# A change to a kernel

A Trainium2 kernel in Tile. Each change is traced through the code before it is run; then its result is given, and at the end why.

## The inputs

From the reference program:

~~~python
kernel_name = 'mk_gnn_resnorm_d2_gnn_r32_e14e48'
~~~

The reference program's inputs, by name, type and shape:

~~~text
x: float32 [3125, 64]
src: int32 [100000]
dst: int32 [100000]
edge_attr_3: float32 [100000, 3]
edge_weight1: float32 [100000, 1]
L0_gnn_Wi: float32 [128, 64]
L0_gnn_bi: float32 [128]
L0_gnn_Wq: float32 [4, 128, 128]
L0_gnn_bq: float32 [4, 128]
L0_gnn_Wk: float32 [4, 128, 128]
L0_gnn_bk: float32 [4, 128]
L0_gnn_Wv: float32 [4, 128, 128]
L0_gnn_bv: float32 [4, 128]
L0_gnn_Ws: float32 [4, 128, 128]
L0_gnn_bs: float32 [4, 128]
L0_gnn_Wbeta: float32 [4, 1, 384]
L0_gnn_ln_g: float32 [4, 128]
L0_gnn_ln_b: float32 [4, 128]
L0_gnn_W1: float32 [4, 512, 128]
L0_gnn_b1: float32 [4, 512]
L0_gnn_W2: float32 [4, 128, 512]
L0_gnn_b2: float32 [4, 128]
L0_gnn_Wo: float32 [64, 128]
L0_gnn_bo: float32 [64]
L1_gnn_mw1: float32 [144, 128]
L1_gnn_mb1: float32 [128]
L1_gnn_mw2: float32 [128, 64]
L1_gnn_mb2: float32 [64]
L1_gnn_uw1: float32 [128, 64]
L1_gnn_ub1: float32 [64]
L1_gnn_uw2: float32 [64, 64]
L1_gnn_ub2: float32 [64]
L1_gnn_ln_g: float32 [64]
L1_gnn_ln_b: float32 [64]
~~~

## The kernel

This version passes the check below. Parts that the changes do not touch are left out, as marked.

~~~python
from contextlib import ExitStack
import concourse.bass as bass
import concourse.tile as tile
from concourse import mybir
from concourse.masks import make_identity
from concourse._compat import with_exitstack
F32 = mybir.dt.float32
BF16 = mybir.dt.bfloat16
I32 = mybir.dt.int32
AF = mybir.ActivationFunctionType
ALU = mybir.AluOpType
AX = mybir.AxisListType
ET = mybir.EngineType
# ... lines 14 to 17 left out
NT = (N + P - 1) // P
# ... lines 19 to 43 left out
DT = 4
# ... lines 45 to 74 left out
def counting_sort(tc, k, dst, dst_c, src_c, w_c, ed_d):
    nc = tc.nc
    with tc.tile_pool(name="sort", bufs=1) as one, tc.tile_pool(name="sortw", bufs=3) as work, \
            tc.tile_pool(name="sortd", bufs=1, space=DRAM) as dram, \
            tc.tile_pool(name="sortp", bufs=1, space=PSUM) as ps1, \
            tc.tile_pool(name="sortq", bufs=4, space=PSUM) as ps4:
# ... lines 81 to 138 left out
        before = one.tile([EP, EP], F32, name="before")
# ... lines 140 to 168 left out
            slot = work.tile([EP, GC], I32, name="slot")
# ... lines 170 to 177 left out
def order_edges(tc, k, edges, dst, dst_c, src_c, w_c, dram):
    nc = tc.nc
    ed_d = dram.tile([ER, 3 * P], I32, name="ed_d")
    with tc.tile_pool(name="order", bufs=1) as one, \
            tc.tile_pool(name="orderp", bufs=1, space=PSUM) as ps:
# ... lines 183 to 199 left out
def sort_edges(tc, k, ed_d, keep, dram, keep2):
    nc = tc.nc
    tg = keep.tile([1, NCP // IC], I32, name="tg")
    src_i = keep.tile([P, NCP], I32, name="src_i")
    dloc = keep.tile([P, NCP], F32, name="dloc")
# ... lines 205 to 208 left out
    goes_on = keep.tile([1, NBAT], F32, name="goes_on")
# ... lines 210 to 216 left out
    with tc.tile_pool(name="sort2", bufs=1) as one, tc.tile_pool(name="sort2w", bufs=2) as work, \
            tc.tile_pool(name="sort2p", bufs=2, space=PSUM) as ps, \
            tc.tile_pool(name="sort2q", bufs=1, space=PSUM) as ps1:
# ... lines 220 to 246 left out
        node = one.tile([T1, IS], F32, name="node")
        nc.vector.tensor_copy(node, edge[:, :, 1])
        before = one.tile([T1, 1], F32, name="before")
        nc.vector.tensor_scalar(node, node, low_b[:T1], None, op0=ALU.is_lt, op1=ALU.add,
                                accum_out=before)
        nc.vector.scalar_tensor_tensor(before, at_f, float(IS), before, op0=ALU.mult, op1=ALU.add)
# ... lines 253 to 391 left out
        n_bad = keep.tile([1, 1], I32, name="n_bad")
# ... lines 393 to 417 left out
        begins = one.tile([P, nb, IS + 1], BF16, name="begins")
# ... lines 419 to 429 left out
        chain = one.tile([1, NBAT, 2, IB + 1], BF16, name="chain")
# ... lines 431 to 455 left out
class Maxima:
    def __init__(self, tc, k, s, keep, ps, work):
        self.tc, self.k, self.s, self.ps, self.work = tc, k, s, ps, work
        nc = tc.nc
        self.rows = [keep.tile([1, HEADS, IB + 1], F32, name=f"rows{i}") for i in range(2)]
        nc.vector.memset(self.rows[0], -BIG)
        self.into = [keep.tile([1, IB, HEADS], F32, name=f"into{i}") for i in range(2)]
# ... lines 463 to 480 left out
        nc, work = self.tc.nc, self.work
        rows, after = self.rows[n % 2], self.rows[(n + 1) % 2]
        begins = work.tile([P, IS + 1], BF16, name="begins")
        nc.sync.dma_start(begins, bcast(self.s["begins_d"][n * IB:, :],
                                        [[IS + 1, IB], [0, HEADS], [1, IS + 1]]))
        chain = work.tile([1, 2, HEADS * (IB + 1)], BF16, name="chain")
# ... lines 487 to 529 left out
            node = work.tile([1, P], F32, name="node", bufs=1)
# ... lines 531 to 553 left out
def tile_numbers(nc, tg, g, engines):
    i = g * GC // IC
    _, v = nc.values_load_multi_w_load_instructions(
        tg[0:1, i:i + TB], engines=engines, min_val=0, max_val=NT - 1,
# ... lines 558 to 561 left out
def node_rows(nc, s, g, work, bufs=2):
# ... lines 563 to 565 left out
def hot_rows(nc, k, row, work, bufs=2):
# ... lines 567 to 569 left out
def hot_cols(nc, k, s, g, work, bufs=2):
# ... lines 571 to 583 left out
def row_tile(nc, pool, row, name, bufs=None):
# ... lines 585 to 589 left out
def edge_sums(tc, k, s, a, ng, beside, early, kept, keep, work, ps, pm):
    nc = tc.nc
    acc = a["acc"]
    maxima = Maxima(tc, k, s, keep, pm, work)
# ... lines 594 to 598 left out
    def fetch(g):
        if kept == "load":
# ... lines 601 to 604 left out
    def one_hot(g):
        if kept != "load":
            hots[g] = hot_rows(nc, k, rows.pop(g), work)
        if kept == "store":
            nc.sync.dma_start(a["hrows_d"][g], hots[g])
    def columns(g):
        if kept == "load":
            cols[g] = work.tile([P, GC, P], F32, name="hcols", bufs=4)
            nc.sync.dma_start(cols[g], a["hcols_d"][g])
    def select(g):
        if g % GT == 0:
            tn["PE"] = tile_numbers(nc, s["tg"], g, [ET.PE])
# ... lines 617 to 649 left out
    def weights(g):
# ... lines 651 to 657 left out
        if kept != "load":
            cols[g] = hot_cols(nc, k, s, g, work)
        if kept == "store":
# ... lines 661 to 670 left out
    def add(g):
        n, b = divmod(g, GB)
        if g % GT == 0:
            tn["DVE"] = tile_numbers(nc, s["tg"], g, [ET.DVE])
# ... lines 675 to 685 left out
    def others(upto):
        nonlocal done
        upto = max(done, int(upto))
        for step in beside[done:upto]:
# ... lines 690 to 692 left out
    at_once = min(14, len(beside))
    per_turn = (len(beside) - at_once) / (ng + 4)
# ... lines 695 to 697 left out
    for g in turns:
# ... lines 699 to 703 left out
        if early and early[0][0] <= g:
            early.pop(0)[1]()
# ... lines 706 to 715 left out
    for _, step in early:
        step()
PAIRS = [(0, 2), (1, 3), (4, 6), (5, 7)]
NS = 4
def dense_steps(tc, k, s, a, keep, work, ps):
# ... lines 721 to 723 left out
    units = [(d, pair) for d in range(DT) for pair in PAIRS]
    live = {}
    dense = keep.tile([P, DT, HEADS, DX], F32, name="dense")
    av = ps.tile([P, len(PAIRS), P], F32, name="av", bufs=1)
    nc.vector.memset(av, 0.0)
    def scores(u, j):
        d, pair = units[u]
        c, n = chunks[j]
        if j == 0:
            live[u] = dict(mx=work.tile([P, 2, len(chunks)], F32, name="mx"), sm=[], s_ps={},
                           t_ps={}, pt={})
        mask = work.tile([P, NS * P], F32, name="mask", bufs=2)
        nc.sync.dma_start(mask[:, :n * P], s["mask_d"][d, :, c * P:(c + n) * P])
        s_ps = [ps.tile([P, NS * P], F32, name=f"d_ps{i}", bufs=1) for i in range(2)]
        for i, h in enumerate(pair):
            r = slice(h // 2 * 32, h // 2 * 32 + 32)
            nc.tensor.matmul(s_ps[i][:, :n * P], qz[r, h % 2, d * P:(d + 1) * P],
                             kt[r, c * P:(c + n) * P], start=True, stop=True)
        live[u]["s_ps"][j] = s_ps, mask
    def masked(u, j):
        n = chunks[j][1]
        s_ps, mask = live[u]["s_ps"].pop(j)
        sm = work.tile([P, 2, NS * P], F32, name="sm", bufs=9)
        live[u]["sm"].append(sm)
        for i in range(2):
            nc.vector.tensor_tensor_reduce(
                out=sm[:, i, :n * P], in0=s_ps[i][:, :n * P], in1=mask[:, :n * P], scale=1.0,
                scalar=-3.0e38, op0=ALU.add, op1=ALU.max, accum_out=live[u]["mx"][:, i, j:j + 1])
    def maxima(u):
        top = work.tile([P, 2], F32, name="dtop")
        nc.vector.tensor_reduce(top, live[u]["mx"], axis=AX.X, op=ALU.max)
        nc.vector.tensor_scalar(top, top, -1e20, -1.0 / DH ** 0.5, op0=ALU.max, op1=ALU.mult)
        live[u]["top"] = top
    def exps(u, j, i):
        n = chunks[j][1]
        sm = live[u]["sm"][j]
        nc.scalar.activation(sm[:, i, :n * P], sm[:, i, :n * P], AF.Exp,
                             scale=1.0 / DH ** 0.5, bias=live[u]["top"][:, i:i + 1])
    def turn(u, i):
        t_ps = ps.tile([P, 2, 2, P], F32, name="pt_ps", bufs=1)
        for x in range(min(2, NT - 2 * i)):
            t = 2 * i + x
            sm = live[u]["sm"][t // NS]
            for y in range(2):
                nc.tensor.transpose(t_ps[:, x, y, :], sm[:, y, t % NS * P:(t % NS + 1) * P],
                                    k.ident)
        live[u]["t_ps"][i] = t_ps
    def turned(u, i):
        n = min(2, NT - 2 * i)
        pt = work.tile([P, 2, 2, P], F32, name="pt")
        nc.scalar.copy(pt[:, :n], live[u]["t_ps"].pop(i)[:, :n])
        live[u]["pt"][i] = pt
    def weigh(u, i):
        d, pair = units[u]
        pt = live[u]["pt"].pop(i)
        for x in range(min(2, NT - 2 * i)):
            t = 2 * i + x
            for y, h in enumerate(pair):
                r = (2 * x + y) * 32
                nc.tensor.matmul(av[r:r + DX, u % len(PAIRS), :], v[:, t, h, :], pt[:, x, y, :],
                                 start=(i == 0), stop=(t + 2 >= NT))
    def result(d):
        out = work.tile([P, len(PAIRS), P], F32, name="dout", bufs=1)
        nc.scalar.copy(out, av)
        t_ps = ps.tile([P, len(PAIRS), 2, 2, 32], F32, name="pt_ps", bufs=1)
        for j in range(len(PAIRS)):
            nc.tensor.transpose(t_ps[:, j].rearrange("p x y d -> p (x y d)"), out[:, j, :],
                                k.ident)
        o = dense[:, d].rearrange("p (a y b) d -> p a b y d", a=2, b=2)
        for a_ in range(2):
            nc.scalar.copy(o[:, a_], t_ps[:, 2 * a_:2 * a_ + 2, 0, :, :DX])
            nc.vector.tensor_add(o[:, a_], o[:, a_], t_ps[:, 2 * a_:2 * a_ + 2, 1, :, :DX])
    NH = (NT + 1) // 2
    NC_ = len(chunks)
    def slot(i):
        def due(at, count, step):
            u, j = divmod(i - at, 15)
            if 0 <= u < len(units) and j < count:
                step(u, j)
        due(19, NH, weigh)
        due(0, 2 * NC_, lambda u, j: scores(u, j // 2) if j % 2 == 0 else None)
        due(18, NH, turned)
        due(15, 2 * NC_, lambda u, j: exps(u, j // 2, j % 2))
        due(17, NH, turn)
        due(1, 2 * NC_, lambda u, j: masked(u, j // 2) if j % 2 == 0 else None)
        due(14, 1, lambda u, j: maxima(u))
        due(19 + NH, 1, lambda u, j: result(units[u][0]) if u % len(PAIRS) == len(PAIRS) - 1
            else None)
        due(19 + NH, 1, lambda u, j: live.pop(u))
    return dense, [lambda i=i: slot(i) for i in range(15 * (len(units) - 1) + 20 + NH)]
def count_edges(tc, k, s, mask_d, first, minus, beside, then):
    nc = tc.nc
    cnt, iota = first
    with tc.tile_pool(name="countw", bufs=3) as work, \
            tc.tile_pool(name="countp", bufs=2, space=PSUM) as ps:
        done = 0
        ls, ws, cs, at = {}, {}, {}, {}
        def sources(i):
            j = CF - C0 + i * IC
            far = work.tile([P, IC, P], F32, name="far")
            for c in range(IC):
                nc.scalar.activation(far[:, c], iota[:, :P], AF.Square,
                                     bias=s["last"][:, 0, j + c:j + c + 1])
            ls[i] = work.tile([P, IC, P], BF16, name="hot_l")
            nc.scalar.activation(ls[i], far, AF.Relu, scale=-1.0, bias=k.ones[:, 0:1])
        def places(i):
            j = CF - C0 + i * IC
            ws[i] = work.tile([P, IC, NT * DW], BF16, name="hot_w")
            for c in range(IC):
                nc.vector.tensor_scalar(ws[i][:, c], iota, s["last"][:, 1, j + c:j + c + 1], None,
                                        op0=ALU.is_equal)
        def product(i):
            cs[i] = ps.tile([P, NT, DW], F32, name="c_ps")
            l, w = ls.pop(i), ws.pop(i)
            for c in range(IC):
                nc.tensor.matmul(cs[i].rearrange("p t w -> p (t w)"), l[:, c], w[:, c],
                                 start=(c == 0), stop=(c == IC - 1))
        def add(i):
            if i % TB == 0:
                n = min(TB, CI - i)
                j = (CF - C0) // IC + i
                _, at["v"] = nc.values_load_multi_w_load_instructions(
                    s["window"][0:1, j:j + n], engines=[ET.DVE], min_val=0, max_val=DT * P - DW,
                    skip_runtime_bounds_check_because="windows are clamped when computed")
            o = cnt[:, :, bass.ds(at["v"][i % TB], DW)]
            nc.vector.tensor_add(o, o, cs.pop(i))
        for i in range(-2, CI + 1):
            for ahead, step in ((2, sources), (1, places), (0, product), (-1, add)):
                if 0 <= i + ahead < CI:
                    step(i + ahead)
            upto = max(0, len(beside) * (i + 1) // CI)
            for step in beside[done:upto]:
                step()
            done = upto
        then()
        for d in range(DT):
            for t in range(0, NT, GC):
                n = min(GC, NT - t)
                t_ps = ps.tile([P, GC, P], F32, name="ct_ps")
                for i in range(n):
                    nc.tensor.transpose(t_ps[:, i, :], cnt[:, t + i, d * P:(d + 1) * P], k.ident)
                none = work.tile([P, GC, P], F32, name="none")
                nc.vector.tensor_scalar(none[:, :n], t_ps[:, :n], 1.0, -BIG, op0=ALU.is_lt,
                                        op1=ALU.mult)
                log = work.tile([P, GC, P], F32, name="log")
                nc.scalar.activation(log[:, :n], t_ps[:, :n], AF.Relu, bias=minus)
                nc.scalar.activation(log[:, :n], log[:, :n], AF.Ln, bias=k.ones[:, 0:1])
                nc.vector.scalar_tensor_tensor(none[:, :n], log[:, :n], DH ** 0.5, none[:, :n],
                                               op0=ALU.mult, op1=ALU.add)
                nc.sync.dma_start(mask_d[d, :, t * P:(t + n) * P],
                                  none[:, :n].rearrange("p i e -> p (i e)"))
def counters(tc, pool):
    nc = tc.nc
    cnt = pool.tile([P, NT, DT * P], F32, name="cnt")
    nc.gpsimd.memset(cnt, 0.0)
    iota_i = pool.tile([P, NT * DW], I32, name="iota_i")
    nc.gpsimd.iota(iota_i, pattern=[[1, NT * DW]], base=0, channel_multiplier=0)
    iota = pool.tile([P, NT * DW], BF16, name="iota_b")
    nc.vector.tensor_copy(iota, iota_i)
    return cnt, iota
BLOCKS = [range(t, min(t + GC, NT)) for t in range(0, NT, GC)]
def mixing(tc, l, a, work, b):
    nc = tc.nc
    tiles = BLOCKS[b]
    n = len(tiles)
    ts = slice(tiles[0], tiles[0] + n)
    out = a["acc"][:, ts, :, :DH]
    x = {}
    def small(name):
        x[name] = work.tile([P, GC], F32, name=name)[:, :n]
        return x[name]
    def wide(t):
        return t.rearrange("p t (h d) -> p t h d", d=DH)
    def load():
        for name, table in (("xr", a["xr_d"]), ("h", a["h_d"])):
            x[name] = work.tile([P, GC, HID], F32, name="mix_" + name)[:, :n]
            nc.sync.dma_start(x[name], table[:, ts, :])
    def divide():
        rden = work.tile([P, GC, HEADS], F32, name="rden")[:, :n]
        nc.vector.tensor_scalar_add(rden, a["acc"][:, ts, :, DH], 1e-16)
        nc.vector.reciprocal(rden, rden)
        o = out.rearrange("p t h d -> p (t h) d")
        nc.vector.tensor_mul(o, o, rden.rearrange("p t h -> p (t h)").unsqueeze(2).to_broadcast(
            [P, n * HEADS, DH]))
    def gate():
        logit = small("beta")
        for i in range(n):
            xw = work.tile([P, HEADS, DH], F32, name="mix_xw")
            nc.vector.tensor_tensor_reduce(
                out=xw, in0=out[:, i], in1=a["w_out"][l % 2].rearrange("p (h d) -> p h d", d=DH),
                scale=1.0, scalar=0.0, op0=ALU.mult, op1=ALU.add, accum_out=logit[:, i:i + 1])
        nc.vector.tensor_add(logit, logit, a["logit_xr"][:, ts])
        nc.vector.tensor_sub(wide(x["xr"]), wide(x["xr"]), out)
    def power():
        nc.scalar.activation(x["beta"], x["beta"], AF.Exp, scale=-1.0)
        nc.vector.tensor_add(wide(x["h"]), wide(x["h"]), out)
    def mix():
        beta = x["beta"]
        nc.vector.tensor_scalar_add(beta, beta, 1.0)
        nc.vector.reciprocal(beta, beta)
        for i in range(n):
            nc.vector.scalar_tensor_tensor(x["h"][:, i, :], x["xr"][:, i, :], beta[:, i:i + 1],
                                           x["h"][:, i, :], op0=ALU.mult, op1=ALU.add)
    def moments():
        mv = x["mv"] = work.tile([P, GC, 2], F32, name="mv")
        for i in range(n):
            bs = work.tile([P, 6], F32, name="bs", bufs=4)
            nc.vector.bn_stats(bs, x["h"][:, i, :])
            nc.vector.bn_aggr(mv[:, i, :], bs)
    def root():
        mean = x["mv"][:, :n, 0]
        inverse_root(nc, work, x["mv"][:, :n, 1], small("rstd"))
        nc.vector.scalar_tensor_tensor(mean, mean, -1.0, x["rstd"], op0=ALU.mult, op1=ALU.mult)
    def scale():
        for i, t in enumerate(tiles):
            nc.scalar.activation(mixed(a, t), x["h"][:, i, :], AF.Identity,
                                 scale=x["rstd"][:, i:i + 1], bias=x["mv"][:, i, 0:1])
    return [load, lambda: None, divide, gate, power, mix, moments, root, scale]
def mixed(a, t):
    return a["acc"][:, t].rearrange("p h d -> p (h d)")[:, :HID]
def attention(tc, k, s, a, l):
    nc = tc.nc
    nc.gpsimd.memset(a["acc"], 0.0)
    def pools(name, groups, dense):
        with tc.tile_pool(name=name + "k", bufs=1) as keep, \
                tc.tile_pool(name=name + "w", bufs=2) as work, \
                tc.tile_pool(name=name + "m", bufs=1) as mw, \
                tc.tile_pool(name=name + "p", bufs=1, space=PSUM) as ps:
            if dense:
# ... lines 953 to 960 stand in the diff
                                                    for step in mixing(tc, l, a, mw, b)],
                          None, keep, work, ps, ps)
    with tc.If(s["general"] == 0) as arm:
        pools("some", SPG, True)
    with arm.Else():
        pools("all", NG, False)
def project(tc, k, a, ht, work, ps, tiles):
    nc = tc.nc
    wcat, bcat = a["wcat"], a["bcat"]
    n = len(tiles)
    t0 = tiles[0]
    for i, t in enumerate(tiles):
        p_ps = ps.tile([P, 2 * HID], F32, name="p_ps")
        nc.tensor.matmul(p_ps, ht[:, i * P:(i + 1) * P], wcat[:, :2 * HID], start=True, stop=True)
        kv = work.tile([P, 2 * HID], F32, name="kv", bufs=3)
        nc.vector.tensor_add(kv, p_ps, bcat[:, :2 * HID])
        nc.sync.dma_start(a["kv_d"][t * P:(t + 1) * P, :], kv)
        nc.scalar.copy(a["v"][:, t, :, :DH], kv[:, HID:].rearrange("p (h d) -> p h d", d=DH))
    x_ps = ps.tile([P, GC * P], F32, name="x_ps", bufs=1)
    nc.tensor.matmul(x_ps[:, :n * P], wcat[:, :HID], ht[:, :n * P], start=True, stop=True)
    nc.scalar.activation(a["kt"][:, t0 * P:(t0 + n) * P], x_ps[:, :n * P], AF.Identity,
                         bias=a["bqk"][:, 0:1])
def project_rest(tc, k, a, ht, work, ps, tiles):
    nc = tc.nc
    wcat, bcat = a["wcat"], a["bcat"]
    n = len(tiles)
    t0 = tiles[0]
    ts = slice(t0, t0 + n)
    xr = work.tile([P, GC, HID], F32, name="xr")
    for i, t in enumerate(tiles):
        p_ps = ps.tile([P, 2 * HID], F32, name="p_ps")
        nc.tensor.matmul(p_ps, ht[:, i * P:(i + 1) * P], wcat[:, 2 * HID:], start=True, stop=True)
        nc.vector.tensor_add(a["q"][:, t, :], p_ps[:, :HID], bcat[:, 2 * HID:3 * HID])
        nc.vector.tensor_add(xr[:, i, :], p_ps[:, HID:], bcat[:, 3 * HID:])
    if t0 == 0:
        x_ps = ps.tile([P, GC * P], F32, name="x_ps", bufs=1)
        nc.tensor.matmul(x_ps[:, :DT * P], wcat[:, 2 * HID:3 * HID], ht[:, :DT * P],
                         start=True, stop=True)
        for j in range(2):
            nc.vector.tensor_scalar(a["qz"][:, j, :], x_ps[:, :DT * P], a["bqk"][:, 1:2],
                                    a["odd"][:, j:j + 1], op0=ALU.add, op1=ALU.mult)
    t_ps = ps.tile([P, GC, P], F32, name="t_ps")
    for i in range(n):
        nc.tensor.transpose(t_ps[:, i, :], ht[:, i * P:(i + 1) * P], k.ident)
    h = work.tile([P, GC, P], F32, name="h_out")
    nc.scalar.copy(h[:, :n], t_ps[:, :n])
    nc.sync.dma_start(a["h_d"][:, ts, :], h[:, :n])
    nc.sync.dma_start(a["xr_d"][:, ts, :], xr[:, :n])
    for i, t in enumerate(tiles):
        row_sum(nc, work, xr[:, i, :], a["w_xr"], a["logit_xr"][:, t:t + 1])
def row_sum(nc, work, x, w, out):
    xw = work.tile([P, HID], F32, name="xw")
    nc.vector.tensor_tensor_reduce(out=xw, in0=x, in1=w, scale=1.0, scalar=0.0, op0=ALU.mult,
                                   op1=ALU.add, accum_out=out)
AHEAD = 5
def gather_rows(nc, s, a, g):
    gather(nc, s, a["kv_d"], g, a["kvg"][g % AHEAD], ORDER)
def out_of_first(tc, k, w, a, ht, work, ps, tiles):
    nc = tc.nc
    n = len(tiles)
    y_ps = ps.tile([P, GC, 64], F32, name="x_ps", bufs=1)
    for i in range(n):
        nc.tensor.matmul(y_ps[:, i, :], ht[:, i * P:(i + 1) * P], a["wo"], start=True, stop=True)
    xs = a["x1"][:, tiles[0]:tiles[0] + n, :]
    nc.vector.tensor_add(xs, xs, y_ps[:, :n, :])
def message_inputs(tc, k, a, work, ps, tiles):
    nc = tc.nc
    n = len(tiles)
    t0 = tiles[0]
    ts = slice(t0, t0 + n)
    t_ps = ps.tile([P, GC, P], F32, name="t_ps")
    for i, t in enumerate(tiles):
        nc.tensor.transpose(t_ps[:64, i, :], a["x1"][:, t, :], k.ident)
    xt = a["xt"][:, t0 * P:(t0 + n) * P]
    nc.scalar.copy(xt, t_ps[:64, :n].rearrange("p i e -> p (i e)"))
    at = work.tile([P, GC, HID], F32, name="at")
    for i in range(n):
        ab_ps = ps.tile([P, 2 * HID], F32, name="p_ps")
        nc.tensor.matmul(ab_ps, xt[:, i * P:(i + 1) * P],
                         a["mab"].rearrange("p j f -> p (j f)"), start=True, stop=True)
# ... lines 1041 to 1081 left out
def node_stage(tc, k, s, w, l, a, dram):
    nc = tc.nc
    with tc.tile_pool(name="nodeo", bufs=1) as wp, tc.tile_pool(name="nodew", bufs=2) as work, \
            tc.tile_pool(name="nodem", bufs=3) as mw, \
            tc.tile_pool(name="nodep", bufs=2, space=PSUM) as ps:
# ... lines 1087 to 1157 left out
def networks(tc, k, w, consts, dram, out):
# ... lines 1159 to 1164 left out
    with tc.tile_pool(name="net0", bufs=1) as hp:
# ... lines 1166 to 1190 left out
        with tc.tile_pool(name="in0", bufs=1) as one, tc.tile_pool(name="in0w", bufs=2) as work:
# ... lines 1192 to 1213 left out
            with tc.tile_pool(name="in0p", bufs=1, space=PSUM) as ps:
# ... lines 1215 to 1217 left out
        with tc.tile_pool(name="net0acc", bufs=1) as ap:
# ... lines 1219 to 1234 left out
def messages(tc, k, s, a, m, groups, work, ps, each):
    nc = tc.nc
    acc = m["acc"]
    ng = len(groups)
# ... lines 1239 to 1252 left out
    def before(g):
        if g % GT == 0:
            tn["PE"] = tile_numbers(nc, s["tg"], g, [ET.PE])
# ... lines 1256 to 1279 left out
    def add(g):
        if g % GT == 0:
            tn["DVE"] = tile_numbers(nc, s["tg"], g, [ET.DVE])
# ... lines 1283 to 1288 left out
    for g in range(-3, ng + 3):
        for at, step in steps:
            if 0 <= g + at < ng:
                step(groups[g + at])
# ... lines 1293 to 1358 left out
def second_network(tc, k, s, w, a, out):
# ... lines 1360 to 1363 left out
    with tc.tile_pool(name="net1", bufs=1) as wp:
# ... lines 1365 to 1387 left out
        def stage(name, groups, early):
            with tc.tile_pool(name=name + "w", bufs=3) as work, \
                    tc.tile_pool(name=name + "u", bufs=2) as uw, \
                    tc.tile_pool(name=name + "p", bufs=1, space=PSUM) as ps:
                todo = [step for b in early for step in update(tc, k, a, m, uw, ps, b, out)]
# ... lines 1393 to 1395 left out
                messages(tc, k, s, a, m, range(groups), work, ps, each)
                late = [b for b in BLOCKS if b not in early]
# ... lines 1398 to 1454 left out
~~~

## The check

Each version is built for the chip and then run in the instruction-level simulator with its race detector on. The run must end, and the outputs must be finite and agree with the reference within bounds. A version can fail by a data race, a semaphore race, a deadlock, NaN or inf, wrong values, a read of memory that it has not written, or a refusal by the build. The simulator fills memory that was never written with NaN and refuses most reads of bytes that still belong to an earlier tile. Tile gives a tile its slot at its first write; tiles of one tag take their slots in the order in which the code first writes them, while other ready work may be reordered; a deadlock over slots is found when the kernel is built. The race detector takes semaphore waits and drains, with what follows from them, as order. Queue order serves between TensorE's matmuls and transposes, except in the row-tile case below; on another engine it does not order a compute instruction's write after an earlier compute instruction's read, whatever the distance. It also counts as data races, when nothing orders them, two engines on one PSUM bank and 32-partition quadrant, reads included; two matmuls from different row tiles of one tiling mode into one bank and quadrant; and two Pool instructions in which different Q7 cores both read or both write the same 16 partitions, the cores being counted from each operand's start partition. A wait on an engine's compute instruction covers its earlier compute instructions. Most reads of SBUF or PSUM bytes last written under another tensor's name are refused, padding included.

## Change 1, to the kernel above

~~~diff
--- before.py
+++ after.py
@@ -953,8 +953,9 @@
                 early = [(upto * IC // GC + LAG + 2, step) for b, upto in DONE.items()
                          for step in mixing(tc, l, a, mw, b)]
                 sums, beside = dense_steps(tc, k, s, a, keep, work, ps)
-                edge_sums(tc, k, s, a, groups, beside, early, "load" if l else "store", keep,
-                          work, ps, ps)
+                with tc.manual_schedule(engines={ET.Activation}):
+                    edge_sums(tc, k, s, a, groups, beside, early, "load" if l else "store", keep,
+                              work, ps, ps)
                 nc.vector.tensor_copy(a["acc"][:, :DT], sums)
             else:
                 edge_sums(tc, k, s, a, groups, [], [(groups + LAG + 2, step) for b in DONE
~~~

### Trace

1. The only hunk wraps the `edge_sums(...)` call of the dense arm in `with tc.manual_schedule(engines={ET.Activation}):`. Arguments, pools, tags, shapes and indices are unchanged. `dense_steps(...)` is called before the block, but it only makes `dense`, `av`, a memset and a list of lambdas. The slots in `beside` are called by `others` inside `edge_sums`, and so are the `early` mixing steps, so all their ScalarE work is inside the block. The `else` arm is not touched.

2. What the wrapper does: its name and its `engines` argument say that ScalarE instructions traced inside keep the order in which the code writes them. The other engines are still scheduled. The builder's code is not printed; this reading is used below. No new operand or byte appears, so legality, space and initialisation are unchanged. The new risk is one kind only: a ScalarE instruction that needs, through another engine or a slot, a ScalarE instruction written later.

3. Mixing steps: do they need a later ScalarE instruction? The pool `mw` has `bufs=1`, and `early` lists all of block b's steps before block b+1's. `power` and `scale` read tiles written by earlier steps, and tiles of block b+1 are written after `scale` of block b is traced. Every need points backwards. It closes with `early.pop(0)[1]()`, which takes them in list order.

4. `pt`, in `work` (`bufs=2` from the pool): `turned` (ScalarE) writes it at offset 18, `weigh` (TensorE) reads it at 19, and in a slot `due(19, NH, weigh)` stands before `due(18, NH, turned)`. At most one older tile is waiting. It closes.

5. `sm`, `bufs=9`: `masked` writes at 1+2j, `exps` changes it at 15+2j and 16+2j, `turn` ends with it at 18+2j. A tile lives 17 slots; 7 chunks per 15 slots give at most 8 or 9 live. `due(17, NH, turn)` precedes `masked` in a slot, so it closes.

6. `pt_ps`, `bufs=1`, has two users of one tag in one pool: `turn` with `[P, 2, 2, P]` and `result` with `[P, len(PAIRS), 2, 2, 32]`. For `turn` alone: in a slot, `due(18, NH, turned)` frees the old tile before `due(17, NH, turn)` writes the next. That is safe in code order.

7. Can `result` fall between a `turn` and its `turned`? `result` of unit u (u = 3, 7, 11, and 15, which no unit follows) runs at slot 15u+19+NH. `turn(u+1, j)` runs at 15u+32+j. They meet at j = NH−13, so for NH ≥ 13 a turn is written in that very slot.

8. NH: the line for `NT` depends on an omitted N, so the value must be bounded. `maxima` at 14 must follow the last `masked` at 1+2(NC_−1), so NC_ is at most 7. `weigh(u+1, 0)` is at 15u+34 and must follow `result`'s copy of `av`, so NH is at most 14. The period of 15 and `maxima` at 14 fit NC_ = 7 exactly, the last mask being at 13; NC_ = 6 would leave slots idle. With NS = 4, seven chunks mean NT from 25 to 28, so NH is 13 or 14. This is an inference from the timetable, not a printed value.

9. With u = 3 and NH = 13 the slot is 77. Code order there: `turn(4, 0)` writes tile A of `pt_ps` on TensorE; then `result(0)` issues `nc.scalar.copy(out, av)`, transposes into tile B of `pt_ps`, and `nc.scalar.copy(o[:, a_], t_ps...)`. `turned(4, 0)`, `nc.scalar.copy(pt[:, :n], live[u]["t_ps"].pop(i)[:, :n])`, comes only in slot 78. With NH = 14 the slot is 78 and the same holds for `turn(4, 1)`.

10. Dependencies: B has the single slot that A holds; A is freed by `turned` on ScalarE. The copies of `o` on ScalarE need B's transposes. With ScalarE free, the scheduler may take `turned` first and nothing blocks, which explains the passing version. With code order on ScalarE, `turned` stands after the copies of `o`: copy waits for transposes, transposes for A's slot, A's slot for `turned`, `turned` for copy. The cycle is complete and does not depend on timing.

11. Other places: `s_ps` is freed by VectorE, `top` and `mx` too; no further ScalarE cycle shows in the printed lines. The ScalarE lines inside the omitted parts of `edge_sums` cannot be judged. Races are not added, since Tile still places the waits.

12. Forecast: the slot cycle on `pt_ps` at the end of the first dense tile is met while the build schedules, before any value exists. The reservation is that NT and the exact meaning of the wrapper are unseen. A deadlock over slots, found by the build, is the expected outcome.

Verdict before the run: it deadlocks (chance of passing: 14 in 100).

### Result

The version deadlocked.

~~~text
DeadlockException: Deadlock detected!
Tile mix_xr_22919 (needed by I-22920, InstDMACopy from kernel.py::900) is waiting for a slot of tag 'mix_xr' (without tag= or offset=, a tile's tag is its name) of pool 'somem' (bufs=1); all of that tag's slots are held by mix_xr_20614.
Tile mix_h_22921 (needed by I-22922, InstDMACopy from kernel.py::900) is waiting for a slot of tag 'mix_h' (without tag= or offset=, a tile's tag is its name) of pool 'somem' (bufs=1); all of that tag's slots are held by mix_h_20616.
Tile node_19813 (needed by I-19814, InstTensorScalarPtr from kernel.py::532) is waiting for a slot of tag 'node' (without tag= or offset=, a tile's tag is its name) of pool 'somew' (bufs=1); all of that tag's slots are held by node_19157.
Tile pt_ps_19133 (needed by I-19134, InstMatmult from kernel.py::790) is waiting for a slot of tag 'pt_ps' (without tag= or offset=, a tile's tag is its name) of pool 'somep' (bufs=1); all of that tag's slots are held by pt_ps_19126.
Tile mask_19360 (needed by I-19361, InstDMACopy from kernel.py::736) is waiting for a slot of tag 'mask' (without tag= or offset=, a tile's tag is its name) of pool 'somew' (bufs=2); all of that tag's slots are held by mask_19211, mask_19288.
Tile chain_20995 (needed by I-20996, InstDMACopy from kernel.py::488) is waiting for a slot of tag 'chain' (without tag= or offset=, a tile's tag is its name) of pool 'somew' (bufs=2); all of that tag's slots are held by chain_19650, chain_20318.
Tile begins_20993 (needed by I-20994, InstDMACopy from kernel.py::484) is waiting for a slot of tag 'begins' (without tag= or offset=, a tile's tag is its name) of pool 'somew' (bufs=2); all of that tag's slots are held by begins_19648, begins_20316.
[cut]
~~~

## Trying a fix

Steps 9 and 10 found it: pt_ps_19133, wanted at line 790 in `result`, waits for pt_ps_19126, `turn`'s tile, whose `turned` stands later in ScalarE order. `result` must precede that slot's `turn`. The message is cut.

~~~diff
--- before.py
+++ after.py
@@ -805,9 +805,9 @@
         due(18, NH, turned)
         due(15, 2 * NC_, lambda u, j: exps(u, j // 2, j % 2))
+        due(19 + NH, 1, lambda u, j: result(units[u][0]) if u % len(PAIRS) == len(PAIRS) - 1
+            else None)
         due(17, NH, turn)
         due(1, 2 * NC_, lambda u, j: masked(u, j // 2) if j % 2 == 0 else None)
         due(14, 1, lambda u, j: maxima(u))
-        due(19 + NH, 1, lambda u, j: result(units[u][0]) if u % len(PAIRS) == len(PAIRS) - 1
-            else None)
         due(19 + NH, 1, lambda u, j: live.pop(u))
     return dense, [lambda i=i: slot(i) for i in range(15 * (len(units) - 1) + 20 + NH)]
~~~

In a slot `turned` now frees the older `pt_ps` tile, `result` takes and empties its own, and only then `turn` writes. The last `weigh` of the unit is one slot earlier, so `av` is complete. No tile or byte is added. The other tags in the message look like backlog behind this cycle. The remaining risk is a second ScalarE order cycle in the left-out lines of `edge_sums` or `Maxima`, hidden until now. Chance of passing: 77 in 100.

The patched version passed the check.

The run confirms that moving `result` breaks the cycle and that the left-out lines, which the forecast could only name as a risk, hide no second one; the patched version was not run on a chip. The patch cures the fault for the check. "`result` must precede that slot's `turn`" is too strong: a tag of its own would also break this cycle, if PSUM has room. The change is kept whole; that slot's `turn` now waits for `result` to empty its tile.

## Why change 1 failed

The rule is that an engine held to written order cannot take a later instruction to free a slot that an earlier one needs, even through another engine. It is read from the wrapper's name and `engines` argument and borne out by the two runs, since its code is not printed. Before the change the same lines were safe because ScalarE could take `turned` ahead of the copies into `o`.

On a chip. The build stops while the instructions are being ordered, so no program exists and nothing reaches a chip.

The trace in hindsight. The forecast was right, and by the true cause: step 10 decided it, with step 9 giving the pair of tiles. One slip does not touch the verdict. Step 11 says that VectorE frees `top`, but its last reader is `exps` on ScalarE, through `bias=live[u]["top"][:, i:i + 1]`; this makes no cycle, since with seven chunks the last `exps` of unit u is written in slot 15u+28, before `maxima` of unit u+1 in slot 15u+29. Step 8 rested on the omitted N and `chunks`; the ids in the message favour NH = 13, since NH = 14 would put the new tile and instructions of a `masked` between `turn` and `result`. Step 2 inferred what the wrapper does, and both runs support that reading. Step 11 left the omitted parts of `edge_sums` open; the patched version, which only moves `result`, shows no further deadlock there.

To carry over. When an engine is pinned to written order, check each tag whose slots can all be held, and first a single-slot tag shared by two users: every pinned instruction that the freeing of a slot needs, directly or through another engine, must be written before any pinned instruction that depends on the tile that takes that slot.
